# A change to a kernel

A Trainium2 kernel in raw Bass. Each change is traced through the code before it is run; then its result is given, and at the end why.

## The inputs

From the reference program:

~~~python
kernel_name = 'mk_seq_postln_d2_jaxref_r8_7d7fcf'
~~~

The reference program's inputs, by name, type and shape:

~~~text
L0_attn_x: float32 [8, 256, 128]
L0_attn_Wq: float32 [128, 128]
L0_attn_bq: float32 [128]
L0_attn_Wk: float32 [128, 128]
L0_attn_bk: float32 [128]
L0_attn_Wv: float32 [128, 128]
L0_attn_bv: float32 [128]
L0_attn_Wo: float32 [128, 128]
L0_attn_bo: float32 [128]
L0_ffn_Ws: float32 [128, 8]
L0_ffn_bs: float32 [8]
L0_ffn_W1: float32 [8, 128, 512]
L0_ffn_b1: float32 [8, 512]
L0_ffn_W2: float32 [8, 512, 128]
L0_ffn_b2: float32 [8, 128]
L1_attn_Wq: float32 [128, 128]
L1_attn_bq: float32 [128]
L1_attn_Wl: float32 [128, 32]
L1_attn_bl: float32 [32]
L1_attn_Wk: float32 [32, 128]
L1_attn_bk: float32 [128]
L1_attn_Wv: float32 [32, 128]
L1_attn_bv: float32 [128]
L1_attn_Wo: float32 [128, 128]
L1_attn_bo: float32 [128]
L1_ffn_keys: float32 [16, 128]
L1_ffn_w1: float32 [16, 512, 128]
L1_ffn_b1: float32 [16, 512]
L1_ffn_w2: float32 [16, 128, 512]
L1_ffn_b2: float32 [16, 128]
L1_ffn_rw: float32 [16, 128]
L1_ffn_rb: float32 [16]
~~~

## The kernel

This version passes the check below. Parts that the changes do not touch are left out, as marked.

~~~python
from contextlib import ExitStack
import numpy as np
import concourse.bass as bass
from concourse import mybir
F32 = mybir.dt.float32
F16 = mybir.dt.float16
BF16 = mybir.dt.bfloat16
I32 = mybir.dt.int32
ALU = mybir.AluOpType
ACT = mybir.ActivationFunctionType
AX = mybir.AxisListType
P = 128
TOK = 2048
NT = TOK // P
L = 256
NB = TOK // L
H = 16
HD = 8
HP = 32
NJ = H // 4
NROW = 3 * HD
MUNIT = 64.0
SCALE = float(np.float32(1.0) / np.sqrt(np.float32(HD)))
# ... lines 24 to 37 left out
EARLY = 12
TURN = [(0, 4), (4, 8), (8, 12), (12, 14), (14, 16)]
WB, W2AT = F, F + NF
WROW = W2AT + F
FIRST, LAST = -6, 4
# ... lines 43 to 52 stand in the diff
        def sb(name, shape, dt=F32):
            return ctx.enter_context(nc.sbuf_tensor(name, shape, dt))
        def sem(name):
            return ctx.enter_context(nc.semaphore(name))
        ident = sb("ident", [P, P])
        ident_h = sb("ident_h", [P, P], F16)
# ... lines 59 to 69 left out
        wo = [sb("wo0", [P, P]), sb("wo1", [P, P])]
        bo = [sb("bo0", [P, P]), sb("bo1", [P, P])]
        XB = sb("XB", [P, NT, P])
# ... lines 73 to 85 left out
        X = sb("X", [P, NT, P])
        XT = sb("XT", [P, TOK])
        Y = sb("Y", [P, NT, P])
        stats = sb("stats", [P, NT, 6])
# ... lines 90 to 99 left out
        aug = [sb(f"aug{i}", [P, 2, 2 * H, HP], F16) for i in range(2)]
# ... lines 101 to 103 left out
        QT2 = sb("QT2", [P, NJ, L], F16)
        mx = sb("mx", [P, 2, H])
        mneg = sb("mneg", [P, 2, H])
        prob = sb("prob", [P, 8, 2, L])
        OT = sb("OT", [P, 2, 2, L])
        rden = sb("rden", [P, 2, 16])
        on = sb("on", [P, 2, H, HD])
        oxT = sb("oxT", [P, L])
# ... lines 112 to 143 left out
        part = [flat[:, int(a):int(b)] for a, b in zip(cuts[:-1], cuts[1:])]
# ... lines 145 to 162 left out
        before = sb("before", [P, P], BF16)
# ... lines 164 to 190 left out
        bank = [ctx.enter_context(nc.psum_tensor(f"bank{i}", [P, 512], F32)) for i in range(8)]
        half = [b[:, :].bitcast(F16) for b in bank]
        S1B, STB, OTB, M5, M6, M7 = (0, 1), (2, 3), 4, 5, 6, 7
        consts_in = sem("consts_in")
        weights_in = sem("weights_in")
# ... lines 196 to 206 left out
        split_step = sem("split_step")
        aug_ready = sem("aug_ready")
# ... lines 209 to 213 left out
        kb_dve = sem("kb_dve")
        bias_step = sem("bias_step")
        rows_ready = sem("rows_ready")
        xb_ready = sem("xb_ready")
        s1_done = sem("s1_done")
        s1_used = sem("s1_used")
        m_step = sem("m_step")
        m_ready = sem("m_ready")
        tq2_done = sem("tq2_done")
        tq2_ready = sem("tq2_ready")
        st_done = sem("st_done")
        exp_done = sem("exp_done")
        av_done = sem("av_done")
# ... lines 227 to 229 left out
        on_ready = sem("on_ready")
        ox_done = sem("ox_done")
        ox_ready = sem("ox_ready")
        pj_done = sem("pj_done")
        y_ready = sem("y_ready")
        batch_stats = sem("batch_stats")
# ... lines 236 to 305 left out
        N_FIRST, N_CONST, N_WEIGHT = 3, 18, 15
        def qk_of(lay, par):
            return (qk, rt1)[par] if lay == 1 else qk
        def st_bank(b, v):
            return bank[(STB + S1B)[v % 4] if last_batch(b) else STB[v % 2]]
# ... lines 311 to 545 left out
        def _(pool):
# ... lines 547 to 571 left out
            def scale(n):
# ... lines 573 to 610 left out
            def pool_slots(lay, j, s):
# ... lines 612 to 616 left out
                if is_tile(lay, j - 4):
# ... lines 618 to 625 left out
                    elif 4 <= j - 4 < NJT[0] - 2:
                        nc.gpsimd.indirect_dma_start(sums_d[sum_buffer(j - 4)], to, slot, None,
                                                     compute_op=ALU.add).then_inc(here, 16)
                    else:
                        nc.gpsimd.indirect_dma_start(sums_d[sum_buffer(j - 4)], to, slot, None).then_inc(here, 16)
            def place_of_each_choice(n):
# ... lines 632 to 634 left out
                nc.gpsimd.tensor_scalar(cum[0][:, at, Z:Z + E1],
                                        selz[:, 1:1 + E1 * NT].rearrange("p (e t) -> p t e", t=NT)[:, at, :], float(TOK),
                                        None, ALU.mult).then_inc(rank_step, 1)
                for r in range(4):
                    a, sh = r % 2, 1 << r
                    pool.wait_ge(rank_step, 6 * n + r + 1)
                    nc.gpsimd.tensor_tensor(cum[1 - a][:, at, Z:Z + E1], cum[a][:, at, Z:Z + E1],
                                            cum[a][:, at, Z - sh:Z + E1 - sh], ALU.add).then_inc(rank_step, 1)
                pool.wait_ge(rank_step, 6 * n + 5)
                nc.gpsimd.tensor_tensor(dest[:, at, :], cum[0][:, at, Z:Z + E1],
                                        row_base[:, at].unsqueeze(2).to_broadcast([P, m, E1]),
                                        ALU.add).then_inc(rank_step, 1)
            pool.wait_ge(first_in, 16 * N_FIRST)
            for lay in range(2):
                if lay == 0:
# ... lines 650 to 652 left out
                    pool.wait_ge(weights_in, 16 * N_WEIGHT)
# ... lines 654 to 672 left out
                if lay == 1:
                    tail_squares(1, EARLY, NT)
                    pool.wait_ge(consts_in, 16 * N_CONST)
# ... lines 676 to 681 left out
        def _(pe):
            def s1(lay, i, par, u):
                g = i + NB * lay
                qt, j, qp = u // 8, (u % 8) // 2, u % 2
                if u == 0:
                    pe.wait_ge(tq_ready, g + 1)
                if u in (0, 4):
                    pe.wait_ge(kb_act, 2 * g + u // 4 + 1)
                    pe.wait_ge(kb_dve, 2 * g + u // 4 + 1)
                if not (isinstance(i, int) and g == 0 and u < 2):
                    pe.wait_ge(s1_used, 16 * g + u - 1)
                nc.tensor.matmul(bank[S1B[u % 2]][:, :], QT[par][:, j, P * qt:P * qt + P],
                                 KB[par][:, j, 2 * qp:2 * qp + 2, :], start=True, stop=True).then_inc(s1_done, 1)
            def st(lay, b, par, v):
                g = b + NB * lay
                j, q = v // 4, v % 4
                if v in (0, 8):
                    pe.wait_ge(tq2_ready, 2 * g + v // 8 + 1)
                if last_batch(b) and v in (2, 3):
                    pe.wait_ge(s1_used, 16 * g + 16)
                elif last_batch(b) and v > 3:
                    pe.wait_ge(exp_done, 16 * g + v - 3)
                elif not (isinstance(b, int) and g == 0 and v < 2):
                    pe.wait_ge(exp_done, 16 * g + v - 1)
                for kt in range(2):
                    last = nc.tensor.matmul(st_bank(b, v)[:, L * kt:L * kt + L],
                                            KB[par][:, j, q, P * kt:P * kt + P], QT2[:, j, :],
                                            start=True, stop=True)
                last.then_inc(st_done, 1)
            def av(lay, b, par, j, kt):
                g = b + NB * lay
                if kt == 0:
# ... lines 714 to 719 left out
                    pe.wait_ge(exp_done, 16 * g + 4 * j + 4)
                for q in range(4):
                    last = nc.tensor.matmul(bank[OTB][HP * q:HP * q + HP, L * (j % 2):L * (j % 2) + L],
                                            vaug[par][:, kt, 4 * j + q, :], prob[:, (4 * j + q) % 8, kt, :],
                                            start=(kt == 0), stop=(kt == 1))
                if kt == 1:
                    last.then_inc(av_done, 1)
# ... lines 727 to 799 stand in the diff
                return xr[:, par, at:at + n]
            def xr_wait(lay, b, par):
                if not (isinstance(b, int) and b < 2):
                    pe.wait_ge(xr_ready[par], 8 * (b - par) + 8 * (NB - 2) * lay)
            def m5_read(b, g):
                if not (isinstance(b, int) and b < 2):
                    pe.wait_ge(tq_ready, g - 1)
                    if not (isinstance(b, int) and b <= 2):
                        pe.wait_ge(tq2_ready, 2 * (g - 2))
            def front_latent(lay, b, par):
                g = b + NB * lay
                xr_wait(lay, b, par)
                m5_read(b, g)
                nc.tensor.matmul(latent_bank(b)[:, 0:L], wl1[:, :], stream(b, par, 0, L), start=True,
                                 stop=True).then_inc(lat_done, 1)
            def front_proj(lay, b, par, t):
# ... lines 816 to 840 left out
            def query_transposes(lay, b, par):
                g = b + NB * lay
                pe.wait_ge(aug_ready, g + 1)
                if not (isinstance(b, int) and b in (0, NB - 1)):
                    pe.wait_ge(qkv_ready, 2 * g + 4)
                for j in range(NJ):
                    for t in range(2):
                        last = nc.tensor.transpose(half[M5][:, L * j + P * t:L * j + P * t + P],
                                                   aug[par][:, t, 4 * j:4 * j + 4, :], ident_h[:, :])
# ... lines 850 to 855 stand in the diff
                for j in range(NJ):
                    for t in range(2):
                        last = nc.tensor.transpose(half[M6][:, L * j + P * t:L * j + P * t + P],
                                                   aug[par][:, t, H + 4 * j:H + 4 * j + 4, :], ident_h[:, :])
                last.then_inc(tk_done, 1)
            def tail_turn(lay, n):
# ... lines 862 to 866 left out
                elif n < 3:
# ... lines 868 to 884 left out
            def tail_turns(lay, i, u):
                if i == NB:
# ... lines 887 to 890 left out
                    if u == 7:
                        pe.wait_ge(tq2_ready, 2 * (NB - 1 + NB * lay) + 2)
# ... lines 893 to 964 left out
            def pe_slots(lay, j, s):
                k = j + NJT[0] * lay
                if is_tile(lay, j + 2):
# ... lines 968 to 970 left out
                    nc.tensor.transpose(slot_bank(0, q), xg[:, q, 0:P], ident[:, :]).then_inc(tp_done, 1)
# ... lines 972 to 1009 left out
            for lay in range(2):
                if lay == 0:
# ... lines 1012 to 1022 left out
                    query_transposes(lay, 0, 0)
                    key_transposes(lay, 0, 0)
                else:
                    join_turn(0)
                    pe.wait_ge(join_xt, 1)
                    front_latent(lay, 0, 0)
                    pe.wait_ge(bias_step, 14)
                    for t in range(2):
                        front_query(0, 0, t)
                    pe.wait_ge(lat_ready, 1)
                    for t in range(2):
                        front_latent_product(0, t)
                    front_latent(lay, 1, 1)
# ... lines 1036 to 1054 stand in the diff
                    pe.wait_ge(prob_ready, 2)
                    nc.tensor.transpose(bank[4][:, 0:P], pr0, ident[:, :]).then_inc(prob_turned, 1)
                    for it in range(NBITS // 2):
                        pe.wait_ge(cnt_ready, it + 1)
                        nc.tensor.matmul(bank[6][:, 0:3], same_col[:, :], cnt[:, 0:3], start=True,
                                         stop=True).then_inc(count_done, 1)
                    pe.wait_ge(thr_ready, 1)
                    nc.tensor.transpose(bank[4][:, 0:P], thr_wide[:, :], ident[:, :]).then_inc(thr_turned, 1)
# ... lines 1063 to 1070 left out
                    last.then_inc(rank_done, 1)
                slot_table(lay)
                pe.wait_ge(w_in, 48 * (E0 + E1 * lay))
                slot_steps(lay, pe, lambda j, s: pe_slots(lay, j, s))
                if lay == 1:
# ... lines 1076 to 1130 stand in the diff
                if not (isinstance(b, int) and g == 0):
                    act.wait_ge(bt_done, 2 * g + pair - 1)
                nc.scalar.copy(OT[:, pair, :, :], bank[OTB][:, :]).then_inc(ot_ready, 1)
            def lat_evac(b):
                act.wait_ge(lat_done, b + 1)
                if not isinstance(b, int) or b > 0:
                    act.wait_ge(proj_done, 2 * (b + NB))
                nc.scalar.activation(latT[0:LAT, :], latent_bank(b)[0:LAT, 0:L], ACT.Identity,
                                     bias=bl1[:, 0:1]).then_inc(lat_ready, 1)
            def keys_evac(lay, b, par, pair):
                g = b + NB * lay
                act.wait_ge(tk_done, g + 1)
                if not (isinstance(b, int) and g < 2):
                    act.wait_ge(st_done, 16 * (g - 2) + 8 * pair + 8)
                for q in range(2):
                    rows, js = slice(HP * q, HP * q + HP), slice(2 * pair, 2 * pair + 2)
                    last = nc.scalar.copy(KB[par][rows, js, q, :],
                                          half[M6][rows, 2 * L * pair:2 * L * pair + 2 * L].rearrange(
                                              "p (j k) -> p j k", j=2))
                last.then_inc(kb_act, 1)
            def front_evac(lay, b, par, t):
                g = b + NB * lay
                if t == 0 and lay == 0 and not (isinstance(b, int) and g == 0):
                    act.wait_ge(rope_step, 7 * g - 1)
                if t == 0 and lay == 1:
                    act.wait_ge(aug_ready, g - 1)
                if t == 0 and not (isinstance(b, int) and g < 2):
                    act.wait_ge(vaug_ready, g - 1)
                act.wait_ge(proj_done, 2 * g + t + 1)
                nc.scalar.copy(qk_of(lay, par)[:, t, :], proj_bank(b, t)[:, 0:2 * P])
                nc.scalar.copy(vraw[par][:, t, :], proj_bank(b, t)[:, 2 * P:3 * P]).then_inc(qkv_ready, 1)
# ... lines 1162 to 1166 left out
            def join_normalise(n):
                if n < 4:
                    act.wait_ge(neg_ready, 2 * n + 2)
                else:
                    act.wait_ge(shift_ready, n - 3)
                for t in range(4 * (n % 4) + join_by_vector(n), 4 * (n % 4) + 4):
                    last = nc.scalar.activation(X[:, t, :], Y[:, t, :], ACT.Identity, bias=nmr[:, t:t + 1],
                                                scale=rstd[:, t:t + 1])
                last.then_inc(join_act, 1)
            def join_evac(c):
                act.wait_ge(join_turned, c + 1)
                nc.scalar.copy(XT[:, CH * c:CH * c + CH], bank[M7][:, :]).then_inc(join_xt, 1)
            def gates_evac(lay, E):
                for c in range(4):
                    act.wait_ge(gt_done, c + 1)
                    nc.scalar.copy(gateT[0:E, CH * c:CH * c + CH], bank[c][0:E, :]).then_inc(gt_ready, 1)
            def act_slots(lay, j, s):
                k = j + NJT[0] * lay
                if is_tile(lay, j + 2):
# ... lines 1186 to 1188 left out
                    nc.scalar.copy(xsT[:, q, :], bank[q % 2][:, 0:P]).then_inc(xsT_ready, 1)
# ... lines 1190 to 1198 left out
                if is_tile(lay, j - 3):
# ... lines 1200 to 1203 left out
                    nc.scalar.activation(yo[:, q, :], bank[6 + q % 2][:, 0:P], ACT.Copy,
                                         scale=gcol[:, (s - 3) % 8:(s - 3) % 8 + 1]).then_inc(yo_ready, 1)
# ... lines 1206 to 1209 left out
            for lay in range(2):
                if lay == 0:
# ... lines 1212 to 1215 left out
                    keys_evac(lay, 0, 0, 0)
                    keys_evac(lay, 0, 0, 1)
                else:
                    table_for(ACT.Exp)
                    act.wait_ge(weights_in, 16 * N_WEIGHT)
                    join_normalise(0)
                    join_evac(0)
                    lat_evac(0)
                    front_evac(lay, 0, 0, 0)
                    front_evac(lay, 0, 0, 1)
                    lat_evac(1)
                    join_normalise(1)
                    keys_evac(lay, 0, 0, 0)
# ... lines 1229 to 1244 stand in the diff
                    nc.scalar.activation(prob_of[lay][:, at, :], lg[:, at, 0:E], ACT.Exp).then_inc(lexp_ready, 1)
                if lay == 0:
                    act.wait_ge(prob_ready, 2)
                    nc.scalar.copy(gate[:, :, 0:E0], prob_of[0]).then_inc(gate_ready, 1)
# ... lines 1249 to 1252 left out
                if lay == 1:
# ... lines 1254 to 1256 left out
                    for n in range(5, 8):
                        root(n)
                        join_normalise(n - 1)
                    join_normalise(7)
        @block.vector
        def _(dve):
            steps = [0]
            def step(ins):
# ... lines 1265 to 1312 stand in the diff
                if not (isinstance(b, int) and g < 2):
                    dve.wait_ge(st_done, 16 * (g - 2) + 8 * pair + 8)
                for q in range(2, 4):
                    rows, js = slice(HP * q, HP * q + HP), slice(2 * pair, 2 * pair + 2)
                    last = nc.vector.tensor_copy(KB[par][rows, js, q, :],
                                                 half[M6][rows, 2 * L * pair:2 * L * pair + 2 * L].rearrange(
                                                     "p (j k) -> p j k", j=2))
                last.then_inc(kb_dve, 1)
            def q_evac(lay, b, par):
                g = b + NB * lay
                dve.wait_ge(tq_done, g + 1)
                if not (isinstance(b, int) and g < 2):
                    dve.wait_ge(s1_done, 16 * (g - 1))
                nc.vector.tensor_copy(QT[par][:, :, :], half[M5]).then_inc(tq_ready, 1)
            def norm(lay, b, pair):
                g = b + NB * lay
                dve.wait_ge(bt_done, 2 * g + pair + 1)
                o = bank[M7][:, :].rearrange("p (h x) -> p h x", x=HP)
                nc.vector.reciprocal(rden[:, pair, :], o[:, :, HD]).then_inc(rden_ready, 1)
                dve.wait_ge(rden_ready, 2 * g + pair + 1)
                if not (isinstance(b, int) and g == 0):
                    dve.wait_ge(ox_done, g)
                for t in range(2):
                    last = nc.vector.tensor_tensor(on[:, t, 8 * pair:8 * pair + 8, :], o[:, 8 * t:8 * t + 8, 0:HD],
                                                   rden[:, pair, 8 * t:8 * t + 8].unsqueeze(2).to_broadcast([P, 8, HD]),
                                                   ALU.mult)
                last.then_inc(on_ready, 1)
            def tail_variance(lay, n):
                t0, t1 = norm_tiles(n)
                dve.wait_ge(batch_stats, NB * lay + NB - 2 + n)
# ... lines 1343 to 1356 left out
            def tail_before(lay, i, u):
                if i == NB and u == 0:
                    tail_variance(lay, 0)
                    tail_scale(lay, 0)
                    if lay == 1:
                        dve.wait_ge(ksq_done, 1)
                        nc.vector.tensor_tensor(br1[:, :], rb[:, :], bank[M6][:, 0:E1], ALU.subtract).then_inc(br_ready, 1)
                if i == NB and u == 7:
                    tail_evac(lay, 0)
                if i == NB + 1 and u == 4:
                    tail_evac(lay, 3)
            def tail_after(lay, i, u):
# ... lines 1369 to 1400 left out
            def join_normalise(n):
                t0 = 4 * (n % 4)
                if n < 4:
                    dve.wait_ge(scale_ready, join_group(n) + 1)
                for t in range(t0, t0 + join_by_vector(n)):
                    last = nc.vector.tensor_scalar(X[:, t, :], Y[:, t, :], mv[:, t, 0:1], rstd[:, t:t + 1],
                                                   ALU.subtract, ALU.mult)
                last.then_inc(join_dve, 1)
            def bc(ap, m, E):
                return ap.unsqueeze(2).to_broadcast([P, m, E])
            def soft_logits(n):
# ... lines 1412 to 1417 left out
                nc.vector.tensor_tensor(lgv, lgv, bc(col[:, at], m, E0), ALU.subtract).then_inc(lsh_ready, 1)
# ... lines 1419 to 1575 left out
            def count_tiles():
# ... lines 1577 to 1585 left out
                nc.vector.tensor_scalar(n_slice[:, n], n_slice[:, n], 4.0, None, ALU.mult).then_inc(count_ready, 1)
            def slot_table(lay):
# ... lines 1588 to 1592 left out
                if lay == 0:
# ... lines 1594 to 1597 left out
                    nc.vector.tensor_tensor(lom[:, 0, 0:J], lo[:, 0:1].to_broadcast([P, J]), tile_at[:, 0:J],
                                            ALU.subtract).then_inc(ej_ready, 1)
# ... lines 1600 to 1618 left out
            def dve_slots(lay, j, s):
                k = j + NJT[0] * lay
                if is_tile(lay, j + 4):
                    q, at = s % 2, bass.ds(j + 4, 1)
                    dve.wait_ge(list_done, k + 5)
                    nc.vector.tensor_scalar(hit[:, q, :], bank[4 + q][:, 0:P], slot_at[:, at], bank[4 + q][:, P:P + 1],
                                            ALU.is_le, ALU.add, accum_out=tok[:, q, :]).then_inc(lstep, 1)
# ... lines 1626 to 1628 left out
                    else:
                        done = NJT[0] + 2 * (j + 4)
                        dve.wait_ge(lstep, done + 1)
                        nc.vector.scalar_tensor_tensor(out=tpad[:, q, :], in0=tok[:, q, :], scalar=float(DUMMY),
                                                       in1=pcol[:, s % 4:s % 4 + 1], op0=ALU.is_ge,
                                                       op1=ALU.mult).then_inc(lstep, 1)
                        dve.wait_ge(lstep, done + 2)
                        nc.vector.tensor_tensor(idx_g[:, s % 4:s % 4 + 1], tok[:, q, :], tpad[:, q, :],
                                                ALU.add).then_inc(idx_ready, 1)
# ... lines 1638 to 1644 left out
                if is_tile(lay, j + 2):
# ... lines 1646 to 1652 left out
                    nc.vector.tensor_copy(gcol[:, q8:q8 + 1], xg[:, q, bass.ds(e + P, 1)]).then_inc(gcol_ready, 1)
# ... lines 1654 to 1664 left out
            def bias_split(at, done):
# ... lines 1666 to 1670 left out
                for r in range(1, 3):
                    out = bsplit[0:3, :] if r == 2 else brest
                    bias_next(nc.vector.scalar_tensor_tensor(out=out[:, at], in0=bpart[r][:, at], scalar=ident[0:3, r:r + 1],
                                                             in1=brest[:, at], op0=ALU.mult, op1=ALU.add), done + 5 + r)
            dve.wait_ge(rows_ready, 1)
            dve.wait_ge(bias_in, 32)
            bias_split(slice(0, 3 * P), 0)
            dve.wait_ge(first_in, 16 * N_FIRST)
            dve.wait_ge(zeroed, 2)
            for lay in range(2):
                if lay == 0:
                    rope(dve, lay, 0, 0)
                    build_aug(dve, lay, 0, 0)
# ... lines 1684 to 1706 stand in the diff
                    select_second_layer()
                slot_table(lay)
                slot_steps(lay, dve, lambda j, s: dve_slots(lay, j, s))
                if lay == 0:
# ... lines 1711 to 1713 left out
def shape_constants():
    inv = (np.float32(1.0) / np.float32(10000.0) ** (np.arange(0, HD, 2, dtype=np.float32) / np.float32(HD))).astype(np.float32)
    ang = np.arange(L, dtype=np.float32)[:, None] * inv[None, :]
    cos, sin = np.cos(ang).astype(np.float32), np.sin(ang).astype(np.float32)
    lay = lambda a: np.ascontiguousarray(a.reshape(2, P, HD).transpose(1, 0, 2))
# ... lines 1719 to 1784 left out
    for par in range(3):
# ... lines 1786 to 1791 left out
~~~

## The check

Each version is built for the chip and then run in the instruction-level simulator with its race detector on. The run must end, and the outputs must be finite and agree with the reference within bounds. A version can fail by a data race, a semaphore race, a deadlock, NaN or inf, wrong values, a read of memory that it has not written, or a refusal by the build. The simulator fills memory that was never written with NaN and refuses most reads of bytes that still belong to an earlier tile.

## Change 1, to the kernel above

~~~diff
--- before.py
+++ after.py
@@ -43,10 +43,11 @@
 PADT = 4
 NBITS = 30
 def soft_units(u):
-    return {2: [0], 3: [1], 4: [2], 5: [3], 6: [4], 7: [5, 6], 8: [7], 9: [8], 10: [9], 11: [10, 11],
-            12: [12], 13: [13], 14: [14], 15: [15]}.get(u, [])
+    return {2: [0, 1], 3: [2], 4: [3], 5: [4], 6: [5], 7: [6], 8: [7], 9: [8], 10: [9], 12: [10, 11],
+            14: [12], 15: [13]}.get(u, [])
 def soft_units_alone(u):
-    return soft_units(2) + soft_units(3) if u == 1 else soft_units(u + 2) if u > 1 else []
+    return {1: [0, 1], 2: [2], 3: [3], 4: [4], 5: [5, 6], 6: [7], 7: [8], 8: [9], 9: [10, 11], 10: [12], 11: [13],
+            12: [14], 13: [15]}.get(u, [])
 def program(nc, d):
     ctx = ExitStack()
     with ctx:
@@ -727,73 +728,123 @@
             def bt(lay, b, pair):
                 g = b + NB * lay
                 pe.wait_ge(ot_ready, 2 * g + pair + 1)
+                if pair == 0 and g > 0:
+                    pe.wait_ge(y_ready, g)
+                if pair == 1:
+                    pe.wait_ge(on_ready, 2 * g + 1)
                 for t in range(2):
                     for jj in range(2):
                         at = P * (2 * t + jj)
                         last = nc.tensor.transpose(bank[M7][:, at:at + P], OT[:, pair, jj, P * t:P * t + P], ident[:, :])
                 last.then_inc(bt_done, 1)
-            def pe_iteration(lay, i, par, mx_on, soft_on, front_on, tail_on):
-                g = i + NB * lay
+            def max_transposes(lay, i, nxt):
+                pe.wait_ge(m_ready, i + NB * lay)
+                for j in range(NJ):
+                    for t in range(2):
+                        last = nc.tensor.transpose(half[M5][:, L * j + P * t:L * j + P * t + P],
+                                                   aug[nxt][:, t, 4 * j:4 * j + 4, :], ident_h[:, :])
+                    if j % 2:
+                        last.then_inc(tq2_done, 1)
+            def out_transposes(lay, b):
+                pe.wait_ge(on_ready, 2 * (b + NB * lay) + 2)
+                for t in range(2):
+                    last = nc.tensor.transpose(bank[M7][:, P * t:P * t + P], on[:, t, :, :], ident[:, :])
+                last.then_inc(ox_done, 1)
+            def out_product(lay, b):
+                pe.wait_ge(ox_ready, b + NB * lay + 1)
+                for t in range(2):
+                    last = nc.tensor.matmul(bank[M7][:, P * t:P * t + P], oxT[:, P * t:P * t + P], wo[lay][:, :],
+                                            start=True, stop=True)
+                last.then_inc(pj_done, 1)
+            def pe_iteration(lay, i, par, soft_on, front_on, tail_on):
                 nxt = 1 - par
+                joined = lay == 1 and i == 0
+                proj_on = i < NB - 2
+                late = 4 if joined else 0
+                if tail_on:
+                    st(lay, i - 2, par, 14)
+                    st(lay, i - 2, par, 15)
+                    bt(lay, i - 2, 0)
                 for u in range(16):
-                    if mx_on:
-                        s1(lay, i, par, u)
-                    if u < 2 and tail_on:
-                        av(lay, i - 2, par, 3, u)
+                    s1(lay, i, par, u)
                     if u == 1 and soft_on:
-                        pe.wait_ge(m_ready, g)
-                        for j in range(NJ):
-                            for t in range(2):
-                                last = nc.tensor.transpose(half[M5][:, L * j + P * t:L * j + P * t + P],
-                                                           aug[nxt][:, t, 4 * j:4 * j + 4, :], ident_h[:, :])
-                            if j % 2:
-                                last.then_inc(tq2_done, 1)
-                    if soft_on:
-                        for v in soft_units(u) if mx_on else soft_units_alone(u):
-                            st(lay, i - 1, nxt, v)
-                    joined = lay == 1 and isinstance(i, int) and i == 0
+                        max_transposes(lay, i, nxt)
+                    if u == 1 and tail_on:
+                        av(lay, i - 2, par, 2, 1)
+                        av(lay, i - 2, par, 3, 0)
+                    if u == 3 and tail_on:
+                        av(lay, i - 2, par, 3, 1)
                     if joined and u == 0:
                         front_proj(lay, 1, 1, 1)
                     if joined and u in (1, 3, 5):
                         join_turn(1 + u // 2)
-                    late = 4 if joined else 0
-                    if front_on and not (isinstance(i, int) and i > NB - 3):
-                        if u == 2 + late and lay == 1:
-                            front_latent(lay, i + 2, par)
-                        if u == 3 + lay + late:
-                            front_proj(lay, i + 2, par, 0)
-                        if u == 5 + lay + late:
-                            front_proj(lay, i + 2, par, 1)
-                    if u == 3 and tail_on:
-                        pe.wait_ge(on_ready, 2 * (g - 2) + 1)
+                    if u == 3 + late and proj_on and lay == 1:
+                        front_latent(lay, i + 2, par)
+                    if u == 5 + late and proj_on:
+                        front_proj(lay, i + 2, par, 0)
+                    if u == 5 and tail_on:
                         bt(lay, i - 2, 1)
-                    if u == 6 and tail_on:
-                        pe.wait_ge(on_ready, 2 * (g - 2) + 2)
-                        for t in range(2):
-                            last = nc.tensor.transpose(bank[M7][:, P * t:P * t + P], on[:, t, :, :], ident[:, :])
-                        last.then_inc(ox_done, 1)
-                    if u == 9 and tail_on:
-                        pe.wait_ge(ox_ready, g - 1)
-                        for t in range(2):
-                            last = nc.tensor.matmul(bank[M7][:, P * t:P * t + P], oxT[:, P * t:P * t + P], wo[lay][:, :],
-                                                    start=True, stop=True)
-                        last.then_inc(pj_done, 1)
-                    if isinstance(i, int) and i >= NB:
-                        tail_turns(lay, i, u)
-                    if u in (7, 8) and soft_on:
-                        av(lay, i - 1, nxt, 0, u - 7)
-                    if u in (10, 11) and soft_on:
-                        av(lay, i - 1, nxt, 1, u - 10)
-                    if u == 12 and front_on:
-                        query_transposes(lay, i + 1, nxt)
+                    if u in (7, 9) and soft_on:
+                        av(lay, i - 1, nxt, 0, u // 9)
+                    if u == 10 and tail_on:
+                        out_transposes(lay, i - 2)
+                    if u == 11 and soft_on:
+                        av(lay, i - 1, nxt, 1, 0)
                     if u == 13 and front_on:
                         key_transposes(lay, i + 1, nxt)
-                    if u == 14 and soft_on:
-                        if tail_on:
-                            pe.wait_ge(y_ready, g - 1)
+                    if u == 13 and soft_on:
+                        av(lay, i - 1, nxt, 1, 1)
+                    if u == 15 and tail_on:
+                        out_product(lay, i - 2)
+                    if u == 15 and front_on:
+                        query_transposes(lay, i + 1, nxt)
+                    if soft_on:
+                        for v in soft_units(u):
+                            st(lay, i - 1, nxt, v)
+                    if u == 12 and proj_on:
+                        front_proj(lay, i + 2, par, 1)
+                    if u == 15 and soft_on:
+                        av(lay, i - 1, nxt, 2, 0)
+            def pe_last_soft(lay):
+                i, par, nxt = NB, 0, 1
+                st(lay, i - 2, par, 14)
+                st(lay, i - 2, par, 15)
+                bt(lay, i - 2, 0)
+                for u in range(16):
+                    if u == 1:
+                        max_transposes(lay, i, nxt)
+                        av(lay, i - 2, par, 2, 1)
+                        av(lay, i - 2, par, 3, 0)
+                        av(lay, i - 2, par, 3, 1)
+                    for v in soft_units_alone(u):
+                        st(lay, i - 1, nxt, v)
+                    if u == 3:
+                        bt(lay, i - 2, 1)
+                    if u == 6:
+                        out_transposes(lay, i - 2)
+                    if u == 9:
+                        out_product(lay, i - 2)
+                    tail_turns(lay, i, u)
+                    if u in (7, 8):
+                        av(lay, i - 1, nxt, 0, u - 7)
+                    if u in (10, 11):
+                        av(lay, i - 1, nxt, 1, u - 10)
+                    if u == 14:
                         bt(lay, i - 1, 0)
-                    if u in (14, 15) and soft_on:
+                    if u in (14, 15):
                         av(lay, i - 1, nxt, 2, u - 14)
+            def pe_last_tail(lay):
+                i, par = NB + 1, 1
+                for u in range(10):
+                    if u < 2:
+                        av(lay, i - 2, par, 3, u)
+                    if u == 3:
+                        bt(lay, i - 2, 1)
+                    if u == 6:
+                        out_transposes(lay, i - 2)
+                    if u == 9:
+                        out_product(lay, i - 2)
+                    tail_turns(lay, i, u)
             def stream(b, par, at, n):
                 if isinstance(b, int) and b < 2:
                     return XT[:, b * L + at:b * L + at + n]
@@ -850,6 +901,7 @@
                 last.then_inc(tq_done, 1)
             def key_transposes(lay, b, par):
                 g = b + NB * lay
+                pe.wait_ge(aug_ready, g + 1)
                 if not (isinstance(b, int) and b == 0):
                     pe.wait_ge(kb_act, 2 * g)
                     pe.wait_ge(kb_dve, 2 * g)
@@ -1036,19 +1088,13 @@
                     query_transposes(lay, 0, 0)
                     key_transposes(lay, 0, 0)
                     front_proj(lay, 1, 1, 0)
-                pe_iteration(lay, 0, 0, True, False, True, False)
-                pe_iteration(lay, 1, 1, True, True, True, False)
-                if lay == 0:
-                    pe.wait_ge(weights_in, 16 * N_WEIGHT)
-                    pe.wait_ge(consts_in, 16 * N_CONST)
-                with pe.Fori(1, NB // 2 - 1) as ih:
-                    i = 2 * ih
-                    pe_iteration(lay, i, 0, True, True, True, True)
-                    pe_iteration(lay, i + 1, 1, True, True, True, True)
-                pe_iteration(lay, NB - 2, 0, True, True, True, True)
-                pe_iteration(lay, NB - 1, 1, True, True, False, True)
-                pe_iteration(lay, NB, 0, False, True, False, True)
-                pe_iteration(lay, NB + 1, 1, False, False, False, True)
+                for i in range(NB):
+                    if i == 2 and lay == 0:
+                        pe.wait_ge(weights_in, 16 * N_WEIGHT)
+                        pe.wait_ge(consts_in, 16 * N_CONST)
+                    pe_iteration(lay, i, i % 2, i > 0, i < NB - 1, i > 1)
+                pe_last_soft(lay)
+                pe_last_tail(lay)
                 tail_turn(lay, 4)
                 tail_logits(lay, 4)
                 if lay == 0:
@@ -1076,55 +1122,77 @@
                     gate_bias(lay, E1)
         @block.scalar
         def _(act):
-            def act_iteration(lay, i, par, mx_on, soft_on, front_on, tail_on):
+            def exps(lay, b, units):
+                g = b + NB * lay
+                for v in units:
+                    act.wait_ge(st_done, 16 * g + v + 1)
+                    if v % 4 == 0 and (g > 0 or v >= 8):
+                        act.wait_ge(av_done, 4 * g + v // 4 - 1)
+                    nc.scalar.activation(prob[:, v % 8, :, :], st_bank(b, v)[:, :], ACT.Exp,
+                                         scale=SCALE).then_inc(exp_done, 1)
+            def max_queries(lay, i):
                 g = i + NB * lay
+                for part in range(2):
+                    act.wait_ge(tq2_done, 2 * g)
+                    if part == 0 and g > 1:
+                        act.wait_ge(st_done, 16 * (g - 1))
+                    at = slice(2 * part, 2 * part + 2)
+                    nc.scalar.copy(QT2[:, at, :], half[M5][:, 2 * L * part:2 * L * part + 2 * L])\
+                        .then_inc(tq2_ready, 1)
+            def out_evac(lay, b):
+                act.wait_ge(ox_done, b + NB * lay + 1)
+                nc.scalar.copy(oxT[:, :], bank[M7][:, 0:L]).then_inc(ox_ready, 1)
+            def act_iteration(lay, i, par, soft_on, front_on, tail_on):
                 nxt = 1 - par
-                for u in range(16):
-                    if u == 1 and soft_on:
-                        for part in range(2):
-                            act.wait_ge(tq2_done, 2 * g)
-                            if part == 0 and not (isinstance(i, int) and g == 1):
-                                act.wait_ge(st_done, 16 * (g - 1))
-                            at = slice(2 * part, 2 * part + 2)
-                            nc.scalar.copy(QT2[:, at, :], half[M5][:, 2 * L * part:2 * L * part + 2 * L])\
-                                .then_inc(tq2_ready, 1)
-                    if soft_on:
-                        for v in soft_units(u):
-                            gb = g - 1
-                            act.wait_ge(st_done, 16 * gb + v + 1)
-                            if v % 4 == 0 and not (isinstance(i, int) and gb == 0 and v < 8):
-                                act.wait_ge(av_done, 4 * gb + v // 4 - 1)
-                            nc.scalar.activation(prob[:, v % 8, :, :], st_bank(i - 1, v)[:, :], ACT.Exp,
-                                                 scale=SCALE).then_inc(exp_done, 1)
-                    if u == 1 and tail_on:
-                        ot_evac(lay, i - 2, 1)
-                    joined = lay == 1 and isinstance(i, int) and i == 0
-                    if joined and u == 0:
-                        front_evac(lay, 1, 1, 1)
-                    if joined and u == 1:
-                        join_evac(1)
-                    if joined and u == 3:
-                        join_evac(2)
-                        join_normalise(3)
-                    if joined and u == 5:
-                        join_evac(3)
-                    late = 4 if joined else 0
-                    proj_on = front_on and not (isinstance(i, int) and i > NB - 3)
-                    if u == 2 + late and proj_on and lay == 1:
-                        lat_evac(i + 2)
-                    if proj_on and u == 3 + lay + late:
-                        front_evac(lay, i + 2, par, 0)
-                    if proj_on and u == 5 + lay + late:
-                        front_evac(lay, i + 2, par, 1)
-                    if u == 7 and tail_on:
-                        act.wait_ge(ox_done, g - 1)
-                        nc.scalar.copy(oxT[:, :], bank[M7][:, 0:L]).then_inc(ox_ready, 1)
-                    if u == 12 and soft_on:
-                        ot_evac(lay, i - 1, 0)
-                    if u == 14 and front_on:
-                        keys_evac(lay, i + 1, nxt, 0)
+                joined = lay == 1 and i == 0
+                proj_on = i < NB - 2
+                if tail_on:
+                    exps(lay, i - 2, (14, 15))
+                if joined:
+                    front_evac(lay, 1, 1, 1)
+                    join_evac(1)
+                    join_evac(2)
+                    join_normalise(3)
+                    join_evac(3)
+                elif i > 0:
+                    keys_evac(lay, i, par, 1)
+                if soft_on:
+                    max_queries(lay, i)
+                    exps(lay, i - 1, (0, 1))
+                if tail_on:
+                    ot_evac(lay, i - 2, 1)
+                if proj_on and lay == 1:
+                    lat_evac(i + 2)
+                if soft_on:
+                    exps(lay, i - 1, range(2, 8))
+                if proj_on:
+                    front_evac(lay, i + 2, par, 0)
+                if soft_on:
+                    exps(lay, i - 1, (8, 9))
+                if tail_on:
+                    out_evac(lay, i - 2)
+                if soft_on:
+                    exps(lay, i - 1, (10, 11))
+                if proj_on:
+                    front_evac(lay, i + 2, par, 1)
                 if front_on:
-                    keys_evac(lay, i + 1, nxt, 1)
+                    keys_evac(lay, i + 1, nxt, 0)
+                if soft_on:
+                    ot_evac(lay, i - 1, 0)
+                    exps(lay, i - 1, (12, 13))
+            def act_last(lay):
+                i = NB
+                exps(lay, i - 2, (14, 15))
+                max_queries(lay, i)
+                exps(lay, i - 1, (0, 1))
+                ot_evac(lay, i - 2, 1)
+                exps(lay, i - 1, range(2, 9))
+                out_evac(lay, i - 2)
+                exps(lay, i - 1, range(9, 14))
+                ot_evac(lay, i - 1, 0)
+                exps(lay, i - 1, (14, 15))
+                ot_evac(lay, i - 1, 1)
+                out_evac(lay, i - 1)
             def ot_evac(lay, b, pair):
                 g = b + NB * lay
                 act.wait_ge(av_done, 4 * g + 2 * pair + 2)
@@ -1229,16 +1297,9 @@
                     keys_evac(lay, 0, 0, 1)
                     front_evac(lay, 1, 1, 0)
                     join_normalise(2)
-                act_iteration(lay, 0, 0, True, False, True, False)
-                act_iteration(lay, 1, 1, True, True, True, False)
-                with act.Fori(1, NB // 2 - 1) as ih:
-                    i = 2 * ih
-                    act_iteration(lay, i, 0, True, True, True, True)
-                    act_iteration(lay, i + 1, 1, True, True, True, True)
-                act_iteration(lay, NB - 2, 0, True, True, True, True)
-                act_iteration(lay, NB - 1, 1, True, True, False, True)
-                act_iteration(lay, NB, 0, False, True, False, True)
-                act_iteration(lay, NB + 1, 1, False, False, False, True)
+                for i in range(NB):
+                    act_iteration(lay, i, i % 2, i > 0, i < NB - 1, i > 1)
+                act_last(lay)
                 E = (E0, E1)[lay]
                 for n, at in enumerate((slice(0, EARLY), slice(EARLY, NT))):
                     act.wait_ge(lsh_ready, 2 * lay + n + 1)
@@ -1265,48 +1326,61 @@
                 steps[0] += 1
                 ins.then_inc(rstep, 1)
                 dve.wait_ge(rstep, steps[0])
-            def dve_iteration(lay, i, par, mx_on, soft_on, front_on, tail_on):
+            def output_added(lay, b):
+                dve.wait_ge(pj_done, b + NB * lay + 1)
+                at = slice(2 * b, 2 * b + 2)
+                nc.vector.tensor_tensor(Y[:, at, :], bank[M7][:, 0:2 * P].rearrange("p (t c) -> p t c", t=2),
+                                        XB[:, at, :], ALU.add).then_inc(y_ready, 1)
+            def output_statistics(lay, b):
+                dve.wait_ge(y_ready, b + NB * lay + 1)
+                for t in range(2):
+                    last = nc.vector.bn_stats(stats[:, 2 * b + t, :], Y[:, 2 * b + t, :])
+                last.then_inc(batch_stats, 1)
+            def dve_iteration(lay, i, par, front_on, tail_on):
                 g = i + NB * lay
                 nxt = 1 - par
                 for u in range(16):
-                    if mx_on:
-                        qt, h = u // 8, 2 * (u % 8)
-                        dve.wait_ge(s1_done, 16 * g + u + 1)
-                        m_at = mx[:, qt, h:h + 2]
-                        nc.vector.tensor_reduce(m_at, bank[S1B[u % 2]][:, :].rearrange("p (j k) -> p j k", j=2), AX.X,
-                                                ALU.max).then_inc(s1_used, 1)
-                    if isinstance(i, int) and i >= NB:
-                        tail_before(lay, i, u)
-                    if u == 4 and tail_on:
+                    qt, h = u // 8, 2 * (u % 8)
+                    dve.wait_ge(s1_done, 16 * g + u + 1)
+                    nc.vector.tensor_reduce(mx[:, qt, h:h + 2],
+                                            bank[S1B[u % 2]][:, :].rearrange("p (j k) -> p j k", j=2), AX.X,
+                                            ALU.max).then_inc(s1_used, 1)
+                    if u == 1 and tail_on:
+                        norm(lay, i - 2, 0)
+                    if u == 7 and tail_on:
                         norm(lay, i - 2, 1)
-                    if u == 10 and tail_on:
-                        dve.wait_ge(pj_done, g - 1)
-                        at = bass.ds(2 * (i - 2), 2)
-                        nc.vector.tensor_tensor(Y[:, at, :], bank[M7][:, 0:2 * P].rearrange("p (t c) -> p t c", t=2),
-                                                XB[:, at, :], ALU.add).then_inc(y_ready, 1)
+                    if u == 11 and i > 2:
+                        output_statistics(lay, i - 3)
                     if u == 13 and front_on:
+                        keys_evac(lay, i + 1, nxt, 0)
+                    if u == 15 and front_on:
                         q_evac(lay, i + 1, nxt)
-                    if u == 11 and tail_on:
-                        dve.wait_ge(y_ready, g - 1)
-                        for t in range(2):
-                            last = nc.vector.bn_stats(stats[:, bass.ds(2 * (i - 2) + t, 1), :], Y[:, bass.ds(2 * (i - 2) + t, 1), :])
-                        last.then_inc(batch_stats, 1)
-                    if isinstance(i, int) and i >= NB:
-                        tail_after(lay, i, u)
-                    if u == 14 and front_on:
-                        keys_evac(lay, i + 1, nxt, 0)
-                    if u == 15 and soft_on:
-                        norm(lay, i - 1, 0)
-                if mx_on:
-                    dve.wait_ge(s1_used, 16 * g + 16)
-                    nc.vector.tensor_scalar(mneg[:, :, :], mx[:, :, :], -1.0 / MUNIT, None, ALU.mult).then_inc(m_step, 1)
-                    dve.wait_ge(m_step, 2 * g + 1)
-                    nc.vector.tensor_copy(aug[par][:, :, 0:H, NROW], mneg[:, :, :]).then_inc(m_step, 1)
-                    dve.wait_ge(m_step, 2 * g + 2)
-                    nc.vector.tensor_tensor(aug[par][:, :, 0:H, NROW + 1], mneg[:, :, :], aug[par][:, :, 0:H, NROW],
-                                            ALU.subtract).then_inc(m_ready, 1)
+                    if u == 15 and tail_on:
+                        output_added(lay, i - 2)
+                dve.wait_ge(s1_used, 16 * g + 16)
+                nc.vector.tensor_scalar(mneg[:, :, :], mx[:, :, :], -1.0 / MUNIT, None, ALU.mult).then_inc(m_step, 1)
+                dve.wait_ge(m_step, 2 * g + 1)
+                nc.vector.tensor_copy(aug[par][:, :, 0:H, NROW], mneg[:, :, :]).then_inc(m_step, 1)
+                dve.wait_ge(m_step, 2 * g + 2)
+                nc.vector.tensor_tensor(aug[par][:, :, 0:H, NROW + 1], mneg[:, :, :], aug[par][:, :, 0:H, NROW],
+                                        ALU.subtract).then_inc(m_ready, 1)
                 if front_on:
                     keys_evac(lay, i + 1, nxt, 1)
+            def dve_last(lay, i):
+                if i == NB:
+                    output_statistics(lay, i - 3)
+                    norm(lay, i - 2, 0)
+                for u in range(16):
+                    tail_before(lay, i, u)
+                    if u == 4:
+                        norm(lay, i - 2, 1)
+                    if u == 10:
+                        output_added(lay, i - 2)
+                    if u == 11:
+                        output_statistics(lay, i - 2)
+                    tail_after(lay, i, u)
+                    if u == 15 and i == NB:
+                        norm(lay, i - 1, 0)
             def keys_evac(lay, b, par, pair):
                 g = b + NB * lay
                 dve.wait_ge(tk_done, g + 1)
@@ -1684,23 +1758,18 @@
                 q_evac(lay, 0, 0)
                 keys_evac(lay, 0, 0, 0)
                 keys_evac(lay, 0, 0, 1)
-                dve_iteration(lay, 0, 0, True, False, True, False)
-                dve_iteration(lay, 1, 1, True, True, True, False)
-                dve.wait_ge(xb_ready, lay + 1)
-                with dve.Fori(1, NB // 2 - 1) as ih:
-                    i = 2 * ih
-                    dve_iteration(lay, i, 0, True, True, True, True)
-                    dve_iteration(lay, i + 1, 1, True, True, True, True)
-                dve_iteration(lay, NB - 2, 0, True, True, True, True)
-                dve_iteration(lay, NB - 1, 1, True, True, False, True)
+                for i in range(NB):
+                    if i == 2:
+                        dve.wait_ge(xb_ready, lay + 1)
+                    dve_iteration(lay, i, i % 2, i < NB - 1, i > 1)
                 if lay == 0:
                     dve.wait_ge(weights_in, 16 * N_WEIGHT)
                     dve.wait_ge(consts_in, 16 * N_CONST)
                     nc.vector.tensor_tensor(ksq[:, :], keysT[:, :], keysT[:, :], ALU.mult).then_inc(wr_ready, 1)
                     nc.vector.scalar_tensor_tensor(out=wr1[:, :], in0=keysT[:, :], scalar=2.0, in1=rwT[:, :],
                                                    op0=ALU.mult, op1=ALU.add).then_inc(wr_ready, 1)
-                dve_iteration(lay, NB, 0, False, True, False, True)
-                dve_iteration(lay, NB + 1, 1, False, False, False, True)
+                dve_last(lay, NB)
+                dve_last(lay, NB + 1)
                 if lay == 0:
                     select_first_layer()
                 else:
~~~

### Trace

1. Hunks in order.
- `soft_units` and `soft_units_alone` become separate tables.
- PE: `bt` gains `y_ready` and `on_ready` waits. Iterations are rewritten: units 14 and 15 of a batch move to the start of iteration b+2, key transposes (M6) come before query transposes (M5), and `front_proj` moves to u = 5 and 12.
- PE: `pe_last_soft` and `pe_last_tail` are new, and `key_transposes` waits on `aug_ready`.
- All three loops become Python loops over NB = 2048/256 = 8.
- ACT: iterations become a flat list with `exps`, `max_queries`, `out_evac`, `act_last`; `keys_evac` pair 1 moves to the next iteration.
- DVE: `norm`, `output_added`, `output_statistics` move; the `xb_ready` wait sits at i == 2.

2. Unit coverage. `soft_units` lists 0 to 13 once; 14 and 15 come from `st(lay, i - 2, par, 14)` and 15, at i = 2..7 and in `pe_last_soft` (batch 6). Batch 7 uses `soft_units_alone`, 0 to 15 once; the removed expression gives the same u = 1..13 lists. ACT issues (14,15), (0,1), 2..7, (8,9), (10,11), (12,13), the same order, so `st_done >= 16g+v+1` keeps its meaning. Coverage is complete.

3. Can the score ring deadlock? At i = 2, st(0,14) waits `exp_done >= 13` and st(0,15) waits 14; ACT issued exps 12 and 13 at the end of iteration 1. ACT then runs exps 14 and 15. `max_queries` waits `tq2_done >= 4` and `st_done >= 16`; both st precede, and the transposes at u = 1 wait only for `m_ready`. st(1,0) at u = 2 waits `exp_done >= 15`. exps v = 0 waits `av_done >= 3`, supplied by `av(..., 2, 1)` at u = 1. v = 4 waits `av_done >= 4`, given at u = 3; v = 8 waits 5, given at u = 9; v = 12 waits 6, given at u = 13. Every supplier comes first on PE, so no cycle forms here.

4. Is KB overwritten before units 14 and 15 read it? Both `keys_evac` pairs wait `st_done >= 16*(g-2)+8*pair+8`. DVE at the end of iteration 1 evacuates batch 2 pair 1 and waits for 16. PE supplies that at the start of iteration 2, before s1(2,0); it needs only ACT's exps 12 and 13. s1 at u = 4 waits `kb_act` 2g+2, which ACT supplies after exps 14 and 15. At i = 0 the preamble has done both pairs, hence `elif i > 0`. Ordered, and live.

5. QT2 and QT. st(b,14) reads the old QT2; `max_queries` waits `st_done >= 16*(g-1)`, which covers all units of batch g-2. `q_evac` at u = 15 waits `s1_done >= 16*(g-1)` for batch i+1, so s1 of batch i-1 is finished. No race.

6. M7 ring. bt(b,0) waits `y_ready >= g`; `output_added(b-1)` ran at u = 15 of the preceding iteration. norm 0 at DVE u = 1 precedes bt(b,1) at PE u = 5 through `on_ready` 2g+1. norm 1 at u = 7 precedes `out_transposes` at u = 10 through 2g+2; `out_evac` precedes `out_product` through `ox_ready`. PE u = 15 then issues query transposes, so DVE's `q_evac` before `output_added` is served too. For layer 1 batch 0, g = 8 and `y_ready >= 8` comes from layer 0. Each wait has an earlier supplier.

7. Do OTB partial sums survive the splits? Between av(2,0) at u = 15 and av(2,1) at the next u = 1 come st, bt, s1 and M5 transposes, none of them in bank 4. The Trainium skill's PSUM page states that a `first_mm` clears bits for a whole bank and quadrant, so another group's start would be fatal; av(3,0) starts only after av(2,1). av(0,*) and av(1,*) do not interleave either. `ot_evac` pair 0 waits `av_done` 4g+2; the matching wait inside `av` lies in left-out lines.

8. The key/query swap. `key_transposes` formerly inherited `aug_ready` and `qkv_ready >= 2g+4` from the query call before it. The new line restores `aug_ready`. Is the lost `qkv_ready` wait needed? Only if `proj_bank(i+2, 1)` is M6, because projection t = 1 is issued at u = 12 and the keys at u = 13. `proj_bank` and the body of `front_proj` are left out. Printed evidence points to M5: `m5_read` guards the front, and the query transposes into M5 wait for both evacuations, 2g+4. With M5, ACT evacuates t = 1 after exps 10 and 11 and the query at u = 15 is released. For batch 1 itself, `aug_ready` follows the building of aug from its projections, so bank sharing there is ordered. This remains a risk, not a shown fault.

9. M5 between `max_transposes` and the front: `m5_read` for b = i+2 waits `tq2_ready >= 2*(g-2)`, both parts of this iteration's ACT copy. For i = NB-2, with no front, st(8) waits `tq2_ready` 2g+2 before query transposes at u = 15. `max_transposes` follows s1(u=0)'s `tq_ready`; `pe_last_soft` inherits it from iteration 7. Closed.

10. Layer 1, i = 0: PE issues `front_proj(1,1,1)` at u = 0, turns 1 to 3 at u = 1, 3, 5, latent at 7, projections at 9 and 12. ACT order is `front_evac`, `join_evac(1)`, `join_evac(2)`, `join_normalise(3)`, `join_evac(3)`, `lat_evac(2)`, matching. For other i, latent u = 3 precedes projection u = 5, and ACT's `lat_evac` lies between `ot_evac` pair 1 (after av(3,1), u = 3) and exps 2. No inversion.

11. The tail. `act_last` runs exps 2..8, then `out_evac(6)`: exps 8 needs av(0,1) at PE u = 8, ahead of `out_product` at u = 9. exps 12 needs av(1,1) at u = 11; `ot_evac(7,0)` follows, feeding bt at u = 14, whose `y_ready >= 7` comes from DVE u = 10. The final `ot_evac` and `out_evac` meet `pe_last_tail` u = 3 and 6. `pe_last_tail` stops at u = 9, dropping `tail_turns` at 10..15; whether those had work is in left-out lines. DVE's `tail_evac(lay, 3)` at u = 4 suggests the last early turn lies before that.

12. Statistics: i = 3..7 give batches 0..4, `dve_last` gives 5, then 6 and 7. `tail_variance(0)` waits 6 batches; `output_statistics(lay, 5)` comes just before it. `output_added` covers 0..5, 6, 7. PE's constant waits precede i = 2, the first use of `ident` in `bt` and of `wo`. Each `bn_stats` row is a legal [P, 6] SBUF output.

13. Forecast: printed waits order every moved access, and no wait cycle appears. The riskiest new access is the key transpose into M6 at u = 13; its added `aug_ready` wait and the `kb_act`/`kb_dve` waits close it provided the projection stays in M5. The remaining doubts are that unseen bank choice (a race) and the shortened tail loop (a hang). A pass is the likelier outcome.

Verdict before the run: it passes the check (chance of passing: 71 in 100).

### Result

The version passed the check.

## Why change 1 passed

A near version failed with a data race:

~~~text
RaceCondition: Single-core race (core 0)
READ(aug1) without proper synchronization with prior op WRITE(aug1) which is Pool instruction #31, but this READ is only synchronized with Pool instructions through #29.
Prior Instruction I-726 :  PL TensorScalarPtr out=[dt.float16@aug1_set+512:[[2048, 128], [16, 32], [1, 8]]] in=[dt.float32@rt1_set+128:[[512, 128], [8, 16], [0, 2], [1, 8]], 1] op0=AluOpType.mult reverse0=False op1=AluOpType.bypass reverse1=False apply_transpose=False is_tensor_scalar_addr=False is_scalar_tensor_tensor=False is_tensor_tensor_scan=False negate_second_output=False  update:S[split_step]++1
[cut]
~~~

From that version to this one:

~~~diff
--- before.py
+++ after.py
@@ -902,4 +902,5 @@
             def key_transposes(lay, b, par):
                 g = b + NB * lay
+                pe.wait_ge(aug_ready, g + 1)
                 if not (isinstance(b, int) and b == 0):
                     pe.wait_ge(kb_act, 2 * g)
~~~

The easiest place to break was the swap in `pe_iteration`. Key transposes now stand at `u == 13` and query transposes at `u == 15`. Before, `query_transposes` ran first on the same PE queue, and its `pe.wait_ge(aug_ready, g + 1)` also covered the key reads behind it. `key_transposes` itself held only `kb_act` and `kb_dve` waits. Those concern the evacuation of M6 into KB, not the writing of `aug`.

The near version has the swap without a wait of its own. Its message names a Pool write at `aug1_set+512`. With H = 16 and HP = 32, 512 elements is the start of slot H, the half that `aug[par][:, t, H + 4 * j:H + 4 * j + 4, :]` reads. The reader was ordered only through Pool #29, while the writer is Pool #31. The reading instruction is cut from the message, but the repair adds only a PE wait in front of the key transposes, and of the printed PE reads of `aug` only theirs touch that half, so the unordered read is theirs. The only differing line is `pe.wait_ge(aug_ready, g + 1)` in `key_transposes`, and with it the version passes.

The rule comes from the message: a read must be ordered after the write it depends on. The line that raises `aug_ready` is left out. The simulator pass shows nothing about the chip.

The trace in hindsight. Step 8 decided it: it saw that key transposes "formerly inherited" `aug_ready` from the query call and that the new line restores it, which is what the near version's race confirms. 

Step 8's choice of M5 for `proj_bank` was inferred from printed waits, with the deciding lines left out, so "printed waits order every moved access" in step 13 rested on it. Steps 7 and 11 also leaned on unseen lines, for a wait inside `av` and for `tail_turns` after u = 9. The pass settles these for the simulator: no race was reported without the `qkv_ready` wait ahead of the keys, and the shortened tail did not hang. It does not reveal which bank `proj_bank` uses.

To carry over. When a change reorders two calls on one engine's queue, list the waits the later call had been getting from the earlier one, and check that the call now issued first has a wait on the writer of each buffer it reads, either its own or one that still stands ahead of it on that queue.
